# A change to a kernel

A Trainium2 kernel in raw Bass. Each change is traced through the code before it is run; then its result is given, and at the end why.

## The inputs

From the reference program:

~~~python
kernel_name = 'mk_flamingo_gated_d1_seqx_r8_4a3878'
~~~

The reference program's inputs, by name, type and shape:

~~~text
x: float32 [16, 128, 128]
ctx_1024: float32 [16, 128, 128]
g_xattn: float32 [1]
g_ffn: float32 [1]
L0_xattn_Wq: float32 [128, 128]
L0_xattn_bq: float32 [128]
L0_xattn_Wk: float32 [128, 128]
L0_xattn_bk: float32 [128]
L0_xattn_Wv: float32 [128, 128]
L0_xattn_bv: float32 [128]
L0_xattn_Wo: float32 [128, 128]
L0_xattn_bo: float32 [128]
L0_ffn_gate_w: float32 [128, 8]
L0_ffn_gate_b: float32 [8]
L0_ffn_w1: float32 [8, 128, 512]
L0_ffn_b1: float32 [8, 512]
L0_ffn_w2: float32 [8, 512, 128]
L0_ffn_b2: float32 [8, 128]
~~~

## The kernel

This version passes the check below. Parts that the changes do not touch are left out, as marked.

~~~python
import numpy as np
import concourse.bass as bass
from concourse import mybir
from contextlib import ExitStack
SEQS, QLEN, D = 16, 128, 128
HEADS, HD = 16, 8
EXPERTS, HID = 8, 512
TOKENS = SEQS * QLEN
P = 128
CHUNK = 4
CT = CHUNK * QLEN
CHUNKS = SEQS // CHUNK
PAIRS = HEADS // 2
TERMS = 6
SLOTS = 8
HALVES = 2
ROWS = 64
RING = 2
NPART = 3
VW = HD + 1
VZ = 2 * VW
HC = HID // P
CAP = TOKENS + P
TILES = TOKENS // P + EXPERTS - 1
XW = D + EXPERTS
RW = 144
SCALE_AT, SHIFT_AT, TOKEN_AT = XW, XW + 1, XW + 2
WROW = HID + HC * D + HC
WARM = 10
EPS = 1e-5
GROUP = CHUNK
GROUPS = SEQS // GROUP
EARLY = -(-((SEQS - GROUP) * QLEN - EXPERTS * (P - 1)) // P)
LATE = TILES - EARLY
FIRST_PACK = (("wk", D), ("bk", 1), ("wq", D), ("bq", 1), ("ident", P), ("bv", 1))
VALUE_PACK = (("wv", D),)
LATE_PACK = (("wo", D), ("wog", EXPERTS), ("gate_w", EXPERTS), ("centre", P), ("wo_rows", D), ("bo_col", 1),
             ("expert_no", EXPERTS), ("region", EXPERTS), ("upto", EXPERTS * EXPERTS), ("tiles_no", TILES),
             ("token_no", SEQS), ("spare", RW))
HALF_PACK = (("identb", P), ("before", P))
ROW_PACK = (("bo", D), ("bog", EXPERTS), ("gate_b", EXPERTS), ("gates", 2))
TERM_PARTS = {"q": (0, 1, 2, 0, 1, 0), "k": (0, 0, 0, 1, 1, 2)}
def build(nc, io):
    fp32, bf16 = mybir.dt.float32, mybir.dt.bfloat16
    i32, u32 = mybir.dt.int32, mybir.dt.uint32
    ALU, ACT, AX = mybir.AluOpType, mybir.ActivationFunctionType, mybir.AxisListType
    ds = bass.ds
    rows_dram = nc.dram_tensor("rows_dram", [EXPERTS * CAP + P, RW], fp32, kind="Internal").ap()
    with ExitStack() as ctx:
        def sb(name, shape, dt=fp32):
            return ctx.enter_context(nc.sbuf_tensor(name, shape, dt))
        def sem(name):
            return ctx.enter_context(nc.semaphore(name))
# ... lines 54 to 56 left out
        def field(pack, fields, name, width=None):
            at = 0
            for n, w in fields:
                if n == name:
                    return packs[pack][:, at:at + (width or w)]
                at += w
        wk, bk, wq, bq, ident, bv = (field("first", FIRST_PACK, n) for n, _ in FIRST_PACK)
        wv = field("value", VALUE_PACK, "wv")
        wox = field("late", LATE_PACK, "wo", XW)
        (_, wog, gate_w, centre, wo_rows, bo_col, expert_no, region, upto, tiles_no, token_no, spare) = (
            field("late", LATE_PACK, n) for n, _ in LATE_PACK)
        upto = upto.rearrange("p (e f) -> p e f", e=EXPERTS)
        token_no = token_no.bitcast(i32)
        identb, before = (field("half", HALF_PACK, n) for n, _ in HALF_PACK)
        box = field("row", ROW_PACK, "bo", XW)
        _, bog, gate_b, gate_in = (field("row", ROW_PACK, n) for n, _ in ROW_PACK)
        gates = sb("gates", [P, 2])
# ... lines 74 to 76 left out
        b2g = sb("b2g", [P, EXPERTS, D])
        x = sb("x", [P, SEQS, XW])
        routed = sb("routed", [P, SEQS, RW])
# ... lines 80 to 90 left out
        stack = {n: sb(f"{n}_stack", [P, CHUNKS, PAIRS, CT], bf16) for n in "qk"}
# ... lines 92 to 112 left out
        done = sb("done", [P, EXPERTS + 1])
        tab8 = sb("tab8", [P, EXPERTS, EXPERTS])
        past = sb("past", [P, LATE, EXPERTS])
        tile_e, tile_r, tile_at = (sb(n, [P, LATE]) for n in ("tile_e", "tile_r", "tile_at"))
        first_at = sb("first_at", [P, 1])
        tab = sb("tab", [1, 2 * TILES], i32)
        pad_rows = sb("pad_rows", [1, EXPERTS], i32)
        R = 6
        assert EARLY < R
        spaces = {n: stack[n][:, 0:3, :, :].rearrange("p c g t -> p (c g t)").bitcast(fp32) for n in "qk"}
        used = {"q": 0, "k": 0}
        def take(n, place_):
            used[place_] += n
            assert used[place_] <= spaces[place_].shape[-1]
            return spaces[place_][:, used[place_] - n:used[place_]]
        wexp = sb("wexp", [P, EXPERTS, WROW])
        w1cur = [take(HID + HC, "q") for u in range(R)]
        rows = [take(RW, "q") for u in range(R)]
        scaled = [take(D, "q") for u in range(R)]
        rowsT = [take(P, "q") for u in range(R)]
        hidT = [take(HC * P, "k").rearrange("p (c t) -> p c t", c=HC) for u in range(R)]
        result = [take(D, "k") for u in range(R)]
        pairs = [ctx.enter_context(nc.psum_tensor(f"pair{i}", [P, 2 * CT], fp32)) for i in range(3)]
        act_bank, dve_bank = (ctx.enter_context(nc.psum_tensor(f"bank{i}", [P, CT], fp32)) for i in (6, 7))
        bank = [pair[:, k * CT:(k + 1) * CT] for pair in pairs for k in range(2)]
# ... lines 138 to 144 left out
        ranks = dve_bank[:, 424:424 + (GROUP + 1) * EXPERTS].rearrange("p (t e) -> p t e", e=EXPERTS)
# ... lines 146 to 152 left out
        s_gates, s_spare = sem("gates_ready"), sem("spare_stored")
# ... lines 154 to 172 left out
            "gate_logits_shifted", "gate_exp_ready", "choice_ready", "earlier_choices_summed", "ranks_ready",
            "row_places_ready"))
        s_scat, s_scat_last = sem("first_rows_scattered"), sem("last_rows_scattered")
        s_taba, s_tabb, s_padrow, s_pad = (sem(n) for n in ("early_table_ready", "late_table_ready", "pad_rows_ready", "pads_stored"))
        s_tile = [sem(f"tile_loaded_{u}") for u in range(R)]
        s_out = [sem(f"result_stored_{u}") for u in range(R)]
        s_wexp, s_b2g, s_w1 = sem("expert_weights_loaded"), sem("b2_gated"), sem("w1_in_place")
        s_z, s_tt, s_ttc, s_up, s_ra, s_rv, s_down, s_xb2, s_res = (sem(n) for n in (
            "rows_scaled", "rows_transposed", "rowsT_ready", "hidden_ready", "relu_by_act", "relu_by_dve",
            "expert_out_ready", "rows_with_b2_ready", "result_ready"))
        class Order:
            def __init__(self, eng, s):
                self.eng, self.sem, self.n = eng, s, 0
            def after(self, ins):
                self.n += 1
                ins.then_inc(self.sem, 1)
                self.eng.wait_ge(self.sem, self.n)
        def wait(eng, s, value):
            if value > 0:
                eng.wait_ge(s, value)
        def chunk(c):
            return slice(c * CHUNK, (c + 1) * CHUNK)
        def tok(u):
            return slice(u * QLEN, (u + 1) * QLEN)
        def seq_of(n):
            return n // CHUNK, tok(n % CHUNK)
        ALL_STACK = 16 * TERMS
        LAG_MT, LAG_S2, LAG_PV, LAG_HT = 1, 2, 3, 4
        STEPS = SEQS + LAG_HT
        FRONT_K, FRONT_Q, FRONT_G = {1: 2, 4: 3}, {2: 2, 5: 3}, {3: 2, 6: 3}
        MOMENTS = {8: 0, 12: 1, 16: 2}
        CHOOSE, WEIGH, PLACE = {9: 0, 13: 1, 17: 2}, {9: 0, 13: 1, 17: 2}, {10: 0, 14: 1, 18: 2}
        def items(n):
            return [n - lag if 0 <= n - lag < SEQS else None for lag in (0, LAG_MT, LAG_S2, LAG_PV, LAG_HT)]
# ... lines 207 to 221 left out
        def front_bank(n, c):
            if c < 2:
                return bank[{"k": (0, 3), "q": (2, 5)}[n][c]]
            return bank[2 * home[n, c, 0]]
        def turned_bank(c):
            return bank[(1, 4)[c]] if c < 2 else bank[2 * home["k", c, 0] + 1]
        def value_bank(c):
            return bank[(6, 7)[c]] if c < 2 else bank[2 * home["q", c, 0] + 1]
        def group(g):
            return slice(g * GROUP, (g + 1) * GROUP)
        def pad(eng, e):
            first = eng.value_load(pad_rows[0:1, e:e + 1], min_val=0, max_val=EXPERTS * CAP)
            eng.dma_start(rows_dram[ds(first, P), :], spare).then_inc(s_pad, 16)
        def out_place(t):
            if t < EARLY - 1:
                return bank[6][:, t * D:(t + 1) * D]
            return bank[5 + (t - EARLY + 1) % 2][:, 0:D]
        PADS_SP = 5
        block = ctx.enter_context(nc.Block())
        @block.sync
        def _(sp):
            def load_x(c):
                sp.dma_start(x[:, chunk(c), 0:D], io["x"][:, chunk(c), :]).then_inc(s_xin[c], 16)
            def load_ctx(c):
                sp.dma_start(ctxT[:, c * CT:(c + 1) * CT], io["ctxT"][:, c * CT:(c + 1) * CT]).then_inc(s_cin[c], 16)
            def slots(c):
                zeros = io["zeros"].to_broadcast([2 * HD, PAIRS * CT])
                for n, slot, source in (("k", 6, io["minus"]), ("k", 7, zeros), ("q", 6, zeros), ("q", 7, zeros)):
                    sp.dma_start(stack[n][slot:P:SLOTS, c].rearrange("r g t -> r (g t)"), source).then_inc(s_slots[c], 16)
            def fill(n, c, k):
                if k == 0:
                    sp.wait_ge(s_high[n], c + 1)
                elif k == 1 and c == 0:
                    sp.wait_ge(s_mid[n], 1)
# ... lines 256 to 260 left out
            def fill_lower(n, c):
                fill(n, c, 1)
                fill(n, c, 2)
# ... lines 264 to 284 left out
            for m in range(SEQS):
                c, u = seq_of(m)
                sp.wait_ge(s_mtc, m + 1)
                sp.dma_start(qst[6:P:32, c, :, u], nmaxT[m % 2][:, :]).then_inc(s_mrow[m % 4], 16)
                if m in later:
                    later[m]()
                if m == 11:
                    sp.dma_start(b2g[:, :, :].rearrange("p e d -> p (e d)"), io["b2"].to_broadcast([P, EXPERTS * D])).then_inc(s_b2, 16)
                    sp.wait_ge(s_late, 16)
                    sp.dma_start(rows_dram[EXPERTS * CAP:EXPERTS * CAP + P, :], spare).then_inc(s_spare, 16)
                if m >= SEQS - EXPERTS:
                    e = m - (SEQS - EXPERTS)
                    sp.dma_start(wexp[:, e, :], io["wexp"][e * P:(e + 1) * P, :]).then_inc(s_wexp, 16)
            def load_tile(t):
                first = sp.value_load(tab[0:1, TILES + t:TILES + t + 1], min_val=0, max_val=EXPERTS * CAP)
                wait(sp, s_out[t % R], 16 * (t // R))
                sp.dma_start(rows[t % R], rows_dram[ds(first, P), :]).then_inc(s_tile[t % R], 16)
            sp.wait_ge(s_taba, 1)
            sp.wait_ge(s_scat, 16 * (SEQS - GROUP))
            for t in range(EARLY):
                load_tile(t)
            sp.wait_ge(s_padrow, 1)
            for e in range(PADS_SP):
                pad(sp, e)
            sp.wait_ge(s_tabb, 1)
            sp.wait_ge(s_spare, 16)
            sp.wait_ge(s_pad, 16 * EXPERTS)
            sp.wait_ge(s_scat_last, 16 * GROUP)
            for t in range(EARLY, TILES):
                load_tile(t)
            for u in range(R):
                sp.wait_ge(s_out[u], 16 * len(range(u, TILES, R)))
        @block.gpsimd
        def _(pool):
            order = Order(pool, s_pool)
            G = nc.gpsimd
# ... lines 321 to 325 left out
            def powers(c):
                pool.wait_ge(s_veps, c + 1)
                order.after(G.tensor_tensor(rstd[:, chunk(c)], veps[:, chunk(c)], power[:, chunk(c)], ALU.pow))
                order.after(G.tensor_tensor(shift[:, chunk(c)], mv[:, chunk(c), 0], rstd[:, chunk(c)], ALU.mult))
                order.after(G.tensor_scalar(shift[:, chunk(c)], shift[:, chunk(c)], -1.0, 0.0, ALU.mult, ALU.add))
                G.tensor_tensor(std[:, chunk(c)], veps[:, chunk(c)], rstd[:, chunk(c)], ALU.mult).then_inc(s_shift1, 1)
            def normalise(c):
                wait(pool, s_xt, c - RING + 1)
# ... lines 334 to 353 left out
            def powers2(g):
                pool.wait_ge(s_veps2, g + 1)
                G.tensor_tensor(rstd2[:, group(g)], veps2[:, group(g)], power[:, group(g)], ALU.pow).then_inc(s_rstd2, 1)
# ... lines 357 to 364 left out
            def scatter(seqs):
                for t in seqs:
                    pool.wait_ge(s_routed, t // GROUP + 1)
                    pool.indirect_dma_start(rows_dram, bass.IndirectOffsetOnAxis(ap=rowpos[:, t:t + 1], axis=0),
                                            routed[:, t, :], None).then_inc(s_scat if t < SEQS - GROUP else s_scat_last, 16)
# ... lines 370 to 377 left out
            for n in range(SEQS):
# ... lines 379 to 411 left out
                elif n == 14:
                    sum_earlier(2)
            pool.wait_ge(s_b2, 16)
            scatter((4, 5, 6))
            powers2(2)
            scatter((7,))
            G.tensor_scalar(b2g[:, :, :].rearrange("p e d -> p (e d)"), b2g[:, :, :].rearrange("p e d -> p (e d)"),
                            gates[:, 1:2], 0.0, ALU.mult, ALU.add).then_inc(s_b2g, 1)
            sum_earlier(3)
            scatter((8, 9, 10, 11))
            powers2(3)
            scatter((12, 13, 14, 15))
            for t in range(TILES):
                pool.wait_ge(s_res, t + 1)
                pool.indirect_dma_start(io["out"], bass.IndirectOffsetOnAxis(
                    ap=rows[t % R][:, TOKEN_AT:TOKEN_AT + 1].bitcast(u32), axis=0), result[t % R], None,
                    bounds_check=TOKENS - 1, oob_is_err=False).then_inc(s_out[t % R], 16)
        @block.scalar
        def _(act):
            A = nc.scalar.activation
            act.dma_start(packs["first"][:, :], io["first"]).then_inc(s_first, 16)
            act.dma_start(ctxT[:, 0:CT], io["ctxT"][:, 0:CT]).then_inc(s_cin[0], 16)
            act.wait_ge(s_ones, 1)
            A(junk[:, :], onesb[:, 0:1], ACT.Exp)
            act.dma_start(packs["value"][:, :], io["value"]).then_inc(s_wv, 16)
            act.dma_start(packs["late"][:, :], io["late"]).then_inc(s_late, 16)
            act.dma_start(packs["row"][:, :], io["row"].to_broadcast([P, packs["row"].shape[1]])).then_inc(s_row, 16)
            act.dma_start(packs["half"][:, :], io["half"]).then_inc(s_half, 16)
            act.wait_ge(s_first, 16)
            def high(n, c):
# ... lines 442 to 446 left out
            def middle(n):
                act.wait_ge(s_rest[n], 1)
                A(part[n][0][:, 1, :], rest[n][0][:, :], ACT.Copy).then_inc(s_mid[n], 1)
            def turn_out(c):
                act.wait_ge(s_xt, c + 1)
                wait(act, s_xg, c - RING + 1)
                A(xnT[c % RING][:, :], turned_bank(c), ACT.Copy).then_inc(s_xtc, 1)
# ... lines 454 to 488 left out
            def gate_exp(g):
                act.wait_ge(s_shift, g + 1)
                A(escore[:, group(g), :], shifted[:, group(g), :], ACT.Exp).then_inc(s_gexp, 1)
            for n in range(STEPS):
# ... lines 493 to 520 left out
                if n in CHOOSE:
                    gate_exp(CHOOSE[n])
            def copy_w1(t):
                e = act.value_load(tab[0:1, t:t + 1], min_val=0, max_val=EXPERTS - 1)
                A(w1cur[t % R], wexp[:, ds(e, 1), HC * D:WROW].rearrange("p a w -> p (a w)"), ACT.Copy).then_inc(s_w1, 1)
            def scale_rows(t):
                act.wait_ge(s_tile[t % R], 16 * (t // R + 1))
                wait(act, s_tt, t - R + 1)
                A(scaled[t % R], rows[t % R][:, 0:D], ACT.Identity, bias=rows[t % R][:, SHIFT_AT:SHIFT_AT + 1],
                  scale=rows[t % R][:, SCALE_AT:SCALE_AT + 1]).then_inc(s_z, 1)
            def turn_rows(t):
                act.wait_ge(s_tt, t + 1)
                wait(act, s_up, t - R + 1)
                A(rowsT[t % R], bank[0][:, 0:P], ACT.Copy).then_inc(s_ttc, 1)
            def relu(t):
                act.wait_ge(s_up, t + 1)
                wait(act, s_down, t - R + 1)
                for c in range(HC if t < EARLY else HC - 1):
                    ins = A(hidT[t % R][:, c, :], bank[1 + t % 2][:, c * P:(c + 1) * P], ACT.Relu,
                            bias=w1cur[t % R][:, HID + c:HID + c + 1])
                ins.then_inc(s_ra, 1)
            act.wait_ge(s_taba, 1)
            act.wait_ge(s_wexp, 16 * EXPERTS)
            for t in range(EARLY):
                copy_w1(t)
            gate_exp(GROUPS - 1)
            act.wait_ge(s_padrow, 1)
            for e in range(PADS_SP, EXPERTS):
                pad(act, e)
            scale_rows(0)
            for t in range(TILES + 1):
                if t + 1 < TILES:
                    scale_rows(t + 1)
                if t < TILES:
                    turn_rows(t)
                if t >= 1:
                    relu(t - 1)
        @block.vector
        def _(dve):
            order = Order(dve, s_chain)
            V = nc.vector
            V.memset(onesb[:, :], 1.0).then_inc(s_ones, 1)
            V.memset(qst[:, 0].rearrange("p g t -> p (g t)").bitcast(fp32), 0.0).then_inc(s_clear["q"], 1)
            for g in range(GROUPS):
                V.memset(chosenb[g][:, GROUP, :], 0.0)
            V.memset(done[:, EXPERTS:EXPERTS + 1], 0.0)
            V.memset(routed[:, :, SCALE_AT:RW], 0.0)
            def first_stats(c):
                dve.wait_ge(s_xin[c], 16)
                for b in range(c * CHUNK, (c + 1) * CHUNK):
                    ins = V.bn_stats(stats[:, b, :], x[:, b, 0:D])
                order.after(ins)
                for b in range(c * CHUNK, (c + 1) * CHUNK):
                    ins = V.bn_aggr(mv[:, b, :], stats[:, b, :])
                order.after(ins)
                V.tensor_scalar(veps[:, chunk(c)], mv[:, chunk(c), 1], EPS, None, ALU.add).then_inc(s_veps, 1)
            def take_rest(n, c):
                dve.wait_ge(s_high[n], c + 1)
                wait(dve, s_low[n], c - RING + 1)
                V.scalar_tensor_tensor(out=rest[n][c % RING][:, :], in0=front_bank(n, c), scalar=bk if n == "k" else bq,
                                       in1=part[n][c % RING][:, 0, :], op0=ALU.add, op1=ALU.subtract).then_inc(s_rest[n], 1)
            def low_part(n):
                dve.wait_ge(s_mid[n], 1)
                V.tensor_tensor(part[n][0][:, 2, :], rest[n][0][:, :], part[n][0][:, 1, :], ALU.subtract).then_inc(s_low[n], 1)
            def x_gate(c, where):
                V.tensor_tensor(x[:, chunk(c), D:XW], where.rearrange("p (t e) -> p t e", e=EXPERTS),
                                std[:, chunk(c)].unsqueeze(2).to_broadcast([P, CHUNK, EXPERTS]), ALU.mult).then_inc(s_xg, 1)
# ... lines 588 to 599 left out
            first_stats(3)
            take_rest("q", 1)
            dve.wait_ge(s_late, 16)
            V.tensor_copy(routed[:, :, TOKEN_AT:TOKEN_AT + 1].bitcast(i32).rearrange("p t o -> p (t o)"), token_no)
            dve.wait_ge(s_gwp, 1)
            V.tensor_copy(gwc[:, :], bank[1][:, 0:EXPERTS]).then_inc(s_gwc, 1)
            dve.wait_ge(s_gox, 1)
# ... lines 607 to 614 left out
            def maxima(q, t):
                if t == 0:
                    wait(dve, s_nm, q - 1)
                dve.wait_ge(s_s1, HALVES * q + t + 1)
                V.reduce_max(smax[q % 2][:, :, CHUNK * t:CHUNK * (t + 1)],
                             pairs[home["score", q, t]][:, :].rearrange("p (h g k) -> p h g k", h=2, g=CHUNK), axis=AX.X)\
                    .then_inc(s_mx, 1)
            def moments(j):
                dve.wait_ge(s_x1, j + 1)
                V.bn_stats(stats2[:, j, :], routed[:, j, 0:D]).then_inc(s_st2, 1)
            def gather_moments(j):
                dve.wait_ge(s_st2, j + 1)
                V.bn_aggr(mv2[:, j, :], stats2[:, j, :]).then_inc(s_ag2, 1)
            def second_veps(g):
                dve.wait_ge(s_ag2, GROUP * (g + 1))
                V.tensor_scalar(veps2[:, group(g)], mv2[:, group(g), 1], EPS, None, ALU.add).then_inc(s_veps2, 1)
            GE = [P, GROUP, EXPERTS]
            def wide(a):
                return a.unsqueeze(2).to_broadcast(GE)
            def all_rows(a):
                return a.unsqueeze(1).to_broadcast(GE)
# ... lines 636 to 670 left out
            def to_places(g):
                of = group(g)
                order.after(V.tensor_tensor(hit[:, of, :], ranks[:, 0:GROUP, :], all_rows(region), ALU.add))
                if g == GROUPS - 1:
                    V.tensor_tensor(pad_rows[:, :], region[0:1, :], ranks[0:1, GROUP, :], ALU.add).then_inc(s_padrow, 1)
                if g >= GROUPS - 2:
                    V.tensor_scalar(count_i[:, :], ranks[:, GROUP, :], float(P - 1 if g == GROUPS - 1 else 0), None, ALU.add)
                order.after(V.tensor_tensor(hit[:, of, :], hit[:, of, :], chosenb[g][:, 0:GROUP, :], ALU.mult))
                order.after(V.reduce_sum(place[:, of], hit[:, of, :], axis=AX.X))
                V.tensor_copy(rowpos[:, of], place[:, of]).then_inc(s_routed, 1)
            E88 = [P, EXPERTS, EXPERTS]
            def past_ends(tiles, of_each):
                shape = [P, tiles, EXPERTS]
                order.after(V.tensor_tensor(tab8[:, :, :], upto, of_each.unsqueeze(1).to_broadcast(E88), ALU.mult))
                order.after(V.reduce_sum(ends[:, :], tab8[:, :, :], axis=AX.X))
                order.after(V.tensor_tensor(past[:, 0:tiles, :], ends[:, :].unsqueeze(1).to_broadcast(shape),
                                            tiles_no[:, 0:tiles].unsqueeze(2).to_broadcast(shape), ALU.is_le))
                order.after(V.reduce_sum(tile_e[:, 0:tiles], past[:, 0:tiles, :], axis=AX.X))
                order.after(V.tensor_tensor(past[:, 0:tiles, :], past[:, 0:tiles, :],
                                            adjust[:, :].unsqueeze(1).to_broadcast(shape), ALU.mult))
                order.after(V.reduce_sum(tile_r[:, 0:tiles], past[:, 0:tiles, :], axis=AX.X))
            def early_table():
                order.after(V.tensor_scalar(count_i[:, :], count_i[:, :], 7, None, ALU.arith_shift_right))
                order.after(V.tensor_copy(full[:, :], count_i[:, :]))
                order.after(V.tensor_scalar(adjust[:, :], full[:, :], -float(P), float(CAP), ALU.mult, ALU.add))
                past_ends(EARLY, full[:, :])
                V.tensor_scalar(tab[:, 0:EARLY], tile_e[0:1, 0:EARLY], float(EXPERTS - 1), None, ALU.min)
                V.scalar_tensor_tensor(out=tab[:, TILES:TILES + EARLY], in0=tiles_no[0:1, 0:EARLY], scalar=float(P),
                                       in1=tile_r[0:1, 0:EARLY], op0=ALU.mult, op1=ALU.add).then_inc(s_taba, 1)
                order.after(V.tensor_tensor(behind[:, :], full[:, :], ends[:, :], ALU.subtract))
                order.after(V.tensor_scalar(behind[:, :], behind[:, :], float(EARLY), 0.0, ALU.add, ALU.max))
                order.after(V.tensor_tensor(done[:, 0:EXPERTS], behind[:, :], full[:, :], ALU.min))
                order.after(V.tensor_tensor(behind[:, :], done[:, 1:EXPERTS + 1], done[:, 0:EXPERTS], ALU.subtract))
                V.tensor_scalar(first_at[:, :], done[:, 0:1], float(P), None, ALU.mult)
            def late_table():
                order.after(V.tensor_scalar(count_i[:, :], count_i[:, :], 7, None, ALU.arith_shift_right))
                order.after(V.tensor_copy(left[:, :], count_i[:, :]))
                order.after(V.tensor_tensor(left[:, :], left[:, :], done[:, 0:EXPERTS], ALU.subtract))
                order.after(V.tensor_tensor(adjust[:, :], behind[:, :], left[:, :], ALU.subtract))
                order.after(V.tensor_scalar(adjust[:, :], adjust[:, :], float(P), float(CAP), ALU.mult, ALU.add))
                past_ends(LATE, left[:, :])
                order.after(V.tensor_scalar(tile_at[:, :], tiles_no[:, 0:LATE], float(P), first_at[:, 0:1], ALU.mult, ALU.add))
                order.after(V.tensor_tensor(tile_r[:, :], tile_at[:, :], tile_r[:, :], ALU.add))
                V.tensor_scalar(tab[:, EARLY:TILES], tile_e[0:1, :], float(EXPERTS - 1), None, ALU.min)
                V.tensor_scalar(tab[:, TILES + EARLY:2 * TILES], tile_r[0:1, :], float(EXPERTS * CAP), None, ALU.min)\
                 .then_inc(s_tabb, 1)
            for n in range(STEPS):
                q, m, s, v, h = items(n)
                j = n - LAG_HT - 1
# ... lines 720 to 764 left out
            weigh(GROUPS - 1)
            dve.wait_ge(s_rank, GROUPS)
            to_places(GROUPS - 1)
            late_table()
            def copy_w1(t):
                e = dve.value_load(tab[0:1, t:t + 1], min_val=0, max_val=EXPERTS - 1)
                wait(dve, s_up, t - R + 1)
                wait(dve, s_ra, t - R + 1)
                V.tensor_copy(w1cur[t % R], wexp[:, ds(e, 1), HC * D:WROW].rearrange("p a w -> p (a w)")).then_inc(s_w1, 1)
            def add_b2(t):
                e = dve.value_load(tab[0:1, t:t + 1], min_val=0, max_val=EXPERTS - 1)
                dve.wait_ge(s_tile[t % R], 16 * (t // R + 1))
                wait(dve, s_out[t % R], 16 * (t // R))
                V.tensor_tensor(result[t % R], rows[t % R][:, 0:D], b2g[:, ds(e, 1), :].rearrange("p a d -> p (a d)"), ALU.add)\
                 .then_inc(s_xb2, 1)
            def relu(t):
                dve.wait_ge(s_up, t + 1)
                dve.wait_ge(s_w1, t + 1)
                c = HC - 1
                V.tensor_scalar(hidT[t % R][:, c, :], bank[3 + t % 2][:, 0:P], w1cur[t % R][:, HID + c:HID + c + 1], 0.0,
                                ALU.add, ALU.max).then_inc(s_rv, 1)
            def add_out(t):
                dve.wait_ge(s_down, max(t + 1, EARLY - 1))
                dve.wait_ge(s_xb2, t + 1)
                V.scalar_tensor_tensor(out=result[t % R], in0=out_place(t), scalar=gates[:, 1:2], in1=result[t % R],
                                       op0=ALU.mult, op1=ALU.add).then_inc(s_res, 1)
            dve.wait_ge(s_tabb, 1)
            dve.wait_ge(s_b2g, 1)
            dve.wait_ge(s_w1, EARLY)
            copy_w1(EARLY)
            for t in range(EARLY):
                add_b2(t)
            for t in range(EARLY):
                add_out(t)
            for t in range(EARLY, TILES + 2):
                if t + 1 < TILES:
                    copy_w1(t + 1)
                if t < TILES:
                    add_b2(t)
                if EARLY <= t - 1 < TILES:
                    relu(t - 1)
                if EARLY <= t - 2 < TILES:
                    add_out(t - 2)
        @block.tensor
        def _(pe):
            M, T = nc.tensor.matmul, nc.tensor.transpose
            def project_k(c):
                pe.wait_ge(s_cin[c], 16)
                M(front_bank("k", c), wk, ctxT[:, c * CT:(c + 1) * CT], start=True, stop=True).then_inc(s_proj["k"], 1)
            def turn_x(c):
                for t in range(CHUNK):
                    ins = T(turned_bank(c)[:, t * P:(t + 1) * P], xn[c % RING][:, t, :], ident)
                ins.then_inc(s_xt, 1)
            def project_q(c):
                pe.wait_ge(s_xtc, c + 1)
                M(front_bank("q", c), wq, xnT[c % RING][:, :], start=True, stop=True).then_inc(s_proj["q"], 1)
            def project_v(c):
                for b in range(CHUNK):
# ... lines 823 to 853 left out
            def rows64(hp):
                return slice(ROWS * hp, ROWS * (hp + 1))
# ... lines 856 to 972 left out
            def turn_rows(t):
                pe.wait_ge(s_z, t + 1)
                wait(pe, s_ttc, t)
                T(bank[0][:, 0:P], scaled[t % R], ident).then_inc(s_tt, 1)
            def up(t):
                pe.wait_ge(s_ttc, t + 1)
                pe.wait_ge(s_w1, t + 1)
                wait(pe, s_ra, t - 1)
                wait(pe, s_rv, t - 1 - EARLY)
                for c in range(HC):
                    out = bank[1 + t % 2][:, c * P:(c + 1) * P] if t < EARLY or c < HC - 1 else bank[3 + t % 2][:, 0:P]
                    ins = M(out, w1cur[t % R][:, c * P:(c + 1) * P], rowsT[t % R], start=True, stop=True)
                ins.then_inc(s_up, 1)
            def down(t):
                e = pe.value_load(tab[0:1, t:t + 1], min_val=0, max_val=EXPERTS - 1)
                if t >= EARLY:
                    pe.wait_ge(s_res, t - 1)
                    pe.wait_ge(s_rv, t - EARLY + 1)
                pe.wait_ge(s_ra, t + 1)
                for c in range(HC):
                    ins = M(out_place(t), hidT[t % R][:, c, :], wexp[:, ds(e, 1), c * D:(c + 1) * D].rearrange("p a d -> p (a d)"),
                            start=c == 0, stop=c == HC - 1)
                ins.then_inc(s_down, 1)
            for t in range(TILES + 2):
                if t == EARLY:
                    pe.wait_ge(s_tabb, 1)
                if t < TILES:
                    turn_rows(t)
                if 1 <= t < TILES + 1:
                    up(t - 1)
                if t >= 2:
                    down(t - 2)
def kernel(x, ctx_1024, g_xattn, g_ffn, L0_xattn_Wq, L0_xattn_bq, L0_xattn_Wk, L0_xattn_bk, L0_xattn_Wv, L0_xattn_bv,
           L0_xattn_Wo, L0_xattn_bo, L0_ffn_gate_w, L0_ffn_gate_b, L0_ffn_w1, L0_ffn_b1, L0_ffn_w2, L0_ffn_b2):
    import concourse.bacc as bacc
    from concourse.bass_utils import run_bass_kernel_spmd
    import ml_dtypes
    a = {k: np.asarray(v) for k, v in dict(
        x=x, ctx=ctx_1024, wq=L0_xattn_Wq, bq=L0_xattn_bq, wk=L0_xattn_Wk, bk=L0_xattn_bk, wv=L0_xattn_Wv,
        bv=L0_xattn_bv, wo=L0_xattn_Wo, bo=L0_xattn_bo, gw=L0_ffn_gate_w, gb=L0_ffn_gate_b, w1=L0_ffn_w1,
        b1=L0_ffn_b1, w2=L0_ffn_w2, b2=L0_ffn_b2, gx=g_xattn, gf=g_ffn).items()}
    def by_parity(w):
        return w.reshape(PAIRS, 2, HD, -1).transpose(1, 2, 0, 3).reshape(D, -1)
    f, e = np.float32, np.arange(EXPERTS)
    spare = np.zeros((P, RW), f)
    spare[:, TOKEN_AT] = np.full(P, TOKENS, np.int32).view(f)
    minus = np.zeros((2 * HD, PAIRS * CT), ml_dtypes.bfloat16)
    minus[0:2 * HD:4] = -1
    values = {
        "wq": by_parity(a["wq"]).T, "wk": by_parity(a["wk"]).T, "wv": a["wv"].T, "wo": a["wo"].T,
        "wog": np.zeros((D, EXPERTS), f), "wo_rows": a["wo"], "bo_col": a["bo"][:, None], "bog": np.zeros((1, EXPERTS), f),
        "centre": (np.eye(D) - np.full((D, D), 1 / D)).astype(f),
        "bq": by_parity(a["bq"]), "bk": by_parity(a["bk"]), "bv": a["bv"][:, None], "bo": a["bo"][None],
        "gates": np.concatenate([a["gx"], a["gf"]])[None], "gate_w": a["gw"], "gate_b": a["gb"][None],
        "ident": np.eye(P, dtype=f), "identb": np.eye(P, dtype=ml_dtypes.bfloat16),
        "before": np.triu(np.ones((P, P)), 1).astype(ml_dtypes.bfloat16),
        "expert_no": np.tile(e.astype(f), (P, 1)), "region": np.tile((e * CAP).astype(f), (P, 1)),
        "upto": np.tile((e[None, :] <= e[:, None]).astype(f).reshape(1, -1), (P, 1)),
        "tiles_no": np.tile(np.arange(TILES, dtype=f), (P, 1)),
        "token_no": (np.arange(SEQS)[None, :] * P + np.arange(P)[:, None]).astype(np.int32).view(f),
        "spare": spare,
    }
    arrays = {
        **{n: np.concatenate([values[k] for k, _ in fields], axis=1)
           for n, fields in (("first", FIRST_PACK), ("value", VALUE_PACK), ("late", LATE_PACK), ("half", HALF_PACK), ("row", ROW_PACK))},
        "zeros": np.zeros((1, PAIRS * CT), ml_dtypes.bfloat16), "minus": minus, "b2": a["b2"].reshape(1, -1),
        "x": a["x"].transpose(1, 0, 2), "ctxT": a["ctx"].transpose(2, 0, 1).reshape(D, TOKENS),
        "wexp": np.concatenate([a["w2"].reshape(EXPERTS, HC, P, D).transpose(0, 2, 1, 3).reshape(EXPERTS, P, HC * D), a["w1"],
                                a["b1"].reshape(EXPERTS, HC, P).transpose(0, 2, 1)], axis=2).reshape(EXPERTS * P, WROW),
    }
    nc = bacc.Bacc("TRN2", target_bir_lowering=False, num_devices=1)
    io, feed = {}, {}
    for name, v in arrays.items():
        v = np.ascontiguousarray(v)
        feed[f"in_{name}"] = v
        io[name] = nc.dram_tensor(f"in_{name}", v.shape, mybir.dt.from_np(v.dtype), kind="ExternalInput").ap()
    io["out"] = nc.dram_tensor("out", [TOKENS, D], mybir.dt.float32, kind="ExternalOutput").ap()
    build(nc, io)
    r = run_bass_kernel_spmd(nc, [feed], core_ids=[0])
    return r.results[0]["out"].reshape(SEQS, QLEN, D)
~~~

## The check

Each version is built for the chip and then run in the instruction-level simulator with its race detector on. The run must end, and the outputs must be finite and agree with the reference within bounds. A version can fail by a data race, a semaphore race, a deadlock, NaN or inf, wrong values, a read of memory that it has not written, or a refusal by the build. The simulator fills memory that was never written with NaN and refuses most reads of bytes that still belong to an earlier tile. The race detector takes semaphore waits and drains, with what follows from them, as order. Queue order serves between TensorE's matmuls and transposes, except in the row-tile case below; on another engine it does not order a compute instruction's write after an earlier compute instruction's read, whatever the distance. It also counts as data races, when nothing orders them, two engines on one PSUM bank and 32-partition quadrant, reads included; two matmuls from different row tiles of one tiling mode into one bank and quadrant; and two Pool instructions in which different Q7 cores both read or both write the same 16 partitions, the cores being counted from each operand's start partition. A wait on an engine's compute instruction covers its earlier compute instructions. Most reads of SBUF or PSUM bytes last written under another tensor's name are refused, padding included.

## Change 1, to the kernel above

~~~diff
--- before.py
+++ after.py
@@ -36,7 +36,7 @@
 VALUE_PACK = (("wv", D),)
 LATE_PACK = (("wo", D), ("wog", EXPERTS), ("gate_w", EXPERTS), ("centre", P), ("wo_rows", D), ("bo_col", 1),
              ("expert_no", EXPERTS), ("region", EXPERTS), ("upto", EXPERTS * EXPERTS), ("tiles_no", TILES),
-             ("token_no", SEQS), ("spare", RW))
+             ("token_no", SEQS), ("row_no", 1), ("spare", RW))
 HALF_PACK = (("identb", P), ("before", P))
 ROW_PACK = (("bo", D), ("bog", EXPERTS), ("gate_b", EXPERTS), ("gates", 2))
 TERM_PARTS = {"q": (0, 1, 2, 0, 1, 0), "k": (0, 0, 0, 1, 1, 2)}
@@ -63,10 +63,9 @@
         wk, bk, wq, bq, ident, bv = (field("first", FIRST_PACK, n) for n, _ in FIRST_PACK)
         wv = field("value", VALUE_PACK, "wv")
         wox = field("late", LATE_PACK, "wo", XW)
-        (_, wog, gate_w, centre, wo_rows, bo_col, expert_no, region, upto, tiles_no, token_no, spare) = (
+        (_, wog, gate_w, centre, wo_rows, bo_col, expert_no, region, upto, tiles_no, token_no, row_no, spare) = (
             field("late", LATE_PACK, n) for n, _ in LATE_PACK)
         upto = upto.rearrange("p (e f) -> p e f", e=EXPERTS)
-        token_no = token_no.bitcast(i32)
         identb, before = (field("half", HALF_PACK, n) for n, _ in HALF_PACK)
         box = field("row", ROW_PACK, "bo", XW)
         _, bog, gate_b, gate_in = (field("row", ROW_PACK, n) for n, _ in ROW_PACK)
@@ -113,13 +112,15 @@
         done = sb("done", [P, EXPERTS + 1])
         tab8 = sb("tab8", [P, EXPERTS, EXPERTS])
         past = sb("past", [P, LATE, EXPERTS])
-        tile_e, tile_r, tile_at = (sb(n, [P, LATE]) for n in ("tile_e", "tile_r", "tile_at"))
+        tile_e, tile_r, tile_at, tile_end = (sb(n, [P, LATE]) for n in ("tile_e", "tile_r", "tile_at", "tile_end"))
+        limit, limit_step = sb("limit", [P, EXPERTS + 1]), sb("limit_step", [P, EXPERTS])
+        again, token = (sb(n, [P, TILES], i32) for n in ("again", "token"))
+        past_limit = sb("past_limit", [P, LATE, EXPERTS])
         first_at = sb("first_at", [P, 1])
         tab = sb("tab", [1, 2 * TILES], i32)
-        pad_rows = sb("pad_rows", [1, EXPERTS], i32)
-        R = 6
+        R, LOADS = 6, 12
         assert EARLY < R
-        spaces = {n: stack[n][:, 0:3, :, :].rearrange("p c g t -> p (c g t)").bitcast(fp32) for n in "qk"}
+        spaces = {n: stack[n][:, :, :, :].rearrange("p c g t -> p (c g t)").bitcast(fp32) for n in "qk"}
         used = {"q": 0, "k": 0}
         def take(n, place_):
             used[place_] += n
@@ -127,11 +128,11 @@
             return spaces[place_][:, used[place_] - n:used[place_]]
         wexp = sb("wexp", [P, EXPERTS, WROW])
         w1cur = [take(HID + HC, "q") for u in range(R)]
-        rows = [take(RW, "q") for u in range(R)]
+        rows = [take(RW, "q") for t in range(TILES)]
         scaled = [take(D, "q") for u in range(R)]
         rowsT = [take(P, "q") for u in range(R)]
         hidT = [take(HC * P, "k").rearrange("p (c t) -> p c t", c=HC) for u in range(R)]
-        result = [take(D, "k") for u in range(R)]
+        result = [take(D, "k") for t in range(TILES)]
         pairs = [ctx.enter_context(nc.psum_tensor(f"pair{i}", [P, 2 * CT], fp32)) for i in range(3)]
         act_bank, dve_bank = (ctx.enter_context(nc.psum_tensor(f"bank{i}", [P, CT], fp32)) for i in (6, 7))
         bank = [pair[:, k * CT:(k + 1) * CT] for pair in pairs for k in range(2)]
@@ -173,9 +174,10 @@
             "gate_logits_shifted", "gate_exp_ready", "choice_ready", "earlier_choices_summed", "ranks_ready",
             "row_places_ready"))
         s_scat, s_scat_last = sem("first_rows_scattered"), sem("last_rows_scattered")
-        s_taba, s_tabb, s_padrow, s_pad = (sem(n) for n in ("early_table_ready", "late_table_ready", "pad_rows_ready", "pads_stored"))
-        s_tile = [sem(f"tile_loaded_{u}") for u in range(R)]
-        s_out = [sem(f"result_stored_{u}") for u in range(R)]
+        s_again = sem("rows_read_again_marked")
+        s_taba, s_tabb = sem("early_table_ready"), sem("late_table_ready")
+        s_tile = [sem(f"tile_loaded_{u}") for u in range(LOADS)]
+        s_out = sem("results_stored")
         s_wexp, s_b2g, s_w1 = sem("expert_weights_loaded"), sem("b2_gated"), sem("w1_in_place")
         s_z, s_tt, s_ttc, s_up, s_ra, s_rv, s_down, s_xb2, s_res = (sem(n) for n in (
             "rows_scaled", "rows_transposed", "rowsT_ready", "hidden_ready", "relu_by_act", "relu_by_dve",
@@ -229,14 +231,10 @@
             return bank[(6, 7)[c]] if c < 2 else bank[2 * home["q", c, 0] + 1]
         def group(g):
             return slice(g * GROUP, (g + 1) * GROUP)
-        def pad(eng, e):
-            first = eng.value_load(pad_rows[0:1, e:e + 1], min_val=0, max_val=EXPERTS * CAP)
-            eng.dma_start(rows_dram[ds(first, P), :], spare).then_inc(s_pad, 16)
         def out_place(t):
             if t < EARLY - 1:
                 return bank[6][:, t * D:(t + 1) * D]
             return bank[5 + (t - EARLY + 1) % 2][:, 0:D]
-        PADS_SP = 5
         block = ctx.enter_context(nc.Block())
         @block.sync
         def _(sp):
@@ -291,29 +289,26 @@
                 if m == 11:
                     sp.dma_start(b2g[:, :, :].rearrange("p e d -> p (e d)"), io["b2"].to_broadcast([P, EXPERTS * D])).then_inc(s_b2, 16)
                     sp.wait_ge(s_late, 16)
+                    fronts = rows_dram[0:EXPERTS * CAP, :].rearrange("(e r) w -> r e w", r=CAP)[0:P]
+                    sp.dma_start(fronts, spare.unsqueeze(1).to_broadcast([P, EXPERTS, RW])).then_inc(s_spare, 16)
                     sp.dma_start(rows_dram[EXPERTS * CAP:EXPERTS * CAP + P, :], spare).then_inc(s_spare, 16)
                 if m >= SEQS - EXPERTS:
                     e = m - (SEQS - EXPERTS)
                     sp.dma_start(wexp[:, e, :], io["wexp"][e * P:(e + 1) * P, :]).then_inc(s_wexp, 16)
             def load_tile(t):
                 first = sp.value_load(tab[0:1, TILES + t:TILES + t + 1], min_val=0, max_val=EXPERTS * CAP)
-                wait(sp, s_out[t % R], 16 * (t // R))
-                sp.dma_start(rows[t % R], rows_dram[ds(first, P), :]).then_inc(s_tile[t % R], 16)
+                wait(sp, s_z, t - LOADS + 1)
+                sp.dma_start(rows[t], rows_dram[ds(first, P), :]).then_inc(s_tile[t % LOADS], 16)
             sp.wait_ge(s_taba, 1)
             sp.wait_ge(s_scat, 16 * (SEQS - GROUP))
             for t in range(EARLY):
                 load_tile(t)
-            sp.wait_ge(s_padrow, 1)
-            for e in range(PADS_SP):
-                pad(sp, e)
             sp.wait_ge(s_tabb, 1)
-            sp.wait_ge(s_spare, 16)
-            sp.wait_ge(s_pad, 16 * EXPERTS)
+            sp.wait_ge(s_spare, 32)
             sp.wait_ge(s_scat_last, 16 * GROUP)
             for t in range(EARLY, TILES):
                 load_tile(t)
-            for u in range(R):
-                sp.wait_ge(s_out[u], 16 * len(range(u, TILES, R)))
+            sp.wait_ge(s_out, 16 * TILES)
         @block.gpsimd
         def _(pool):
             order = Order(pool, s_pool)
@@ -422,10 +417,13 @@
             powers2(3)
             scatter((12, 13, 14, 15))
             for t in range(TILES):
+                if t == EARLY - 1:
+                    pool.wait_ge(s_again, 1)
+                pool.wait_ge(s_tile[t % LOADS], 16 * (t // LOADS + 1))
+                order.after(G.tensor_tensor(token[:, t:t + 1], rows[t][:, TOKEN_AT:TOKEN_AT + 1].bitcast(i32), again[:, t:t + 1], ALU.add))
                 pool.wait_ge(s_res, t + 1)
-                pool.indirect_dma_start(io["out"], bass.IndirectOffsetOnAxis(
-                    ap=rows[t % R][:, TOKEN_AT:TOKEN_AT + 1].bitcast(u32), axis=0), result[t % R], None,
-                    bounds_check=TOKENS - 1, oob_is_err=False).then_inc(s_out[t % R], 16)
+                pool.indirect_dma_start(io["out"], bass.IndirectOffsetOnAxis(ap=token[:, t:t + 1].bitcast(u32), axis=0), result[t], None,
+                                        bounds_check=TOKENS - 1, oob_is_err=False).then_inc(s_out, 16)
         @block.scalar
         def _(act):
             A = nc.scalar.activation
@@ -524,10 +522,10 @@
                 e = act.value_load(tab[0:1, t:t + 1], min_val=0, max_val=EXPERTS - 1)
                 A(w1cur[t % R], wexp[:, ds(e, 1), HC * D:WROW].rearrange("p a w -> p (a w)"), ACT.Copy).then_inc(s_w1, 1)
             def scale_rows(t):
-                act.wait_ge(s_tile[t % R], 16 * (t // R + 1))
+                act.wait_ge(s_tile[t % LOADS], 16 * (t // LOADS + 1))
                 wait(act, s_tt, t - R + 1)
-                A(scaled[t % R], rows[t % R][:, 0:D], ACT.Identity, bias=rows[t % R][:, SHIFT_AT:SHIFT_AT + 1],
-                  scale=rows[t % R][:, SCALE_AT:SCALE_AT + 1]).then_inc(s_z, 1)
+                A(scaled[t % R], rows[t][:, 0:D], ACT.Identity, bias=rows[t][:, SHIFT_AT:SHIFT_AT + 1],
+                  scale=rows[t][:, SCALE_AT:SCALE_AT + 1]).then_inc(s_z, 1)
             def turn_rows(t):
                 act.wait_ge(s_tt, t + 1)
                 wait(act, s_up, t - R + 1)
@@ -543,18 +541,17 @@
             act.wait_ge(s_wexp, 16 * EXPERTS)
             for t in range(EARLY):
                 copy_w1(t)
-            gate_exp(GROUPS - 1)
-            act.wait_ge(s_padrow, 1)
-            for e in range(PADS_SP, EXPERTS):
-                pad(act, e)
-            scale_rows(0)
-            for t in range(TILES + 1):
-                if t + 1 < TILES:
-                    scale_rows(t + 1)
-                if t < TILES:
-                    turn_rows(t)
-                if t >= 1:
-                    relu(t - 1)
+                if t == 1:
+                    gate_exp(GROUPS - 1)
+            for first, last in ((0, EARLY), (EARLY, TILES)):
+                scale_rows(first)
+                for t in range(first, last + 1):
+                    if t + 1 < last:
+                        scale_rows(t + 1)
+                    if t < last:
+                        turn_rows(t)
+                    if t > first:
+                        relu(t - 1)
         @block.vector
         def _(dve):
             order = Order(dve, s_chain)
@@ -564,6 +561,8 @@
             for g in range(GROUPS):
                 V.memset(chosenb[g][:, GROUP, :], 0.0)
             V.memset(done[:, EXPERTS:EXPERTS + 1], 0.0)
+            V.memset(again[:, 0:EARLY], 0)
+            V.memset(limit[:, EXPERTS:EXPERTS + 1], float(EXPERTS * CAP + P))
             V.memset(routed[:, :, SCALE_AT:RW], 0.0)
             def first_stats(c):
                 dve.wait_ge(s_xin[c], 16)
@@ -600,7 +599,7 @@
             first_stats(3)
             take_rest("q", 1)
             dve.wait_ge(s_late, 16)
-            V.tensor_copy(routed[:, :, TOKEN_AT:TOKEN_AT + 1].bitcast(i32).rearrange("p t o -> p (t o)"), token_no)
+            V.tensor_copy(routed[:, :, TOKEN_AT].bitcast(i32), token_no.bitcast(i32))
             dve.wait_ge(s_gwp, 1)
             V.tensor_copy(gwc[:, :], bank[1][:, 0:EXPERTS]).then_inc(s_gwc, 1)
             dve.wait_ge(s_gox, 1)
@@ -672,7 +671,7 @@
                 of = group(g)
                 order.after(V.tensor_tensor(hit[:, of, :], ranks[:, 0:GROUP, :], all_rows(region), ALU.add))
                 if g == GROUPS - 1:
-                    V.tensor_tensor(pad_rows[:, :], region[0:1, :], ranks[0:1, GROUP, :], ALU.add).then_inc(s_padrow, 1)
+                    V.tensor_tensor(limit[:, 0:EXPERTS], region, ranks[:, GROUP, :], ALU.add)
                 if g >= GROUPS - 2:
                     V.tensor_scalar(count_i[:, :], ranks[:, GROUP, :], float(P - 1 if g == GROUPS - 1 else 0), None, ALU.add)
                 order.after(V.tensor_tensor(hit[:, of, :], hit[:, of, :], chosenb[g][:, 0:GROUP, :], ALU.mult))
@@ -686,6 +685,8 @@
                 order.after(V.tensor_tensor(past[:, 0:tiles, :], ends[:, :].unsqueeze(1).to_broadcast(shape),
                                             tiles_no[:, 0:tiles].unsqueeze(2).to_broadcast(shape), ALU.is_le))
                 order.after(V.reduce_sum(tile_e[:, 0:tiles], past[:, 0:tiles, :], axis=AX.X))
+                if tiles == LATE:
+                    V.tensor_tensor(past_limit[:, :, :], past[:, :, :], limit_step[:, :].unsqueeze(1).to_broadcast(shape), ALU.mult)
                 order.after(V.tensor_tensor(past[:, 0:tiles, :], past[:, 0:tiles, :],
                                             adjust[:, :].unsqueeze(1).to_broadcast(shape), ALU.mult))
                 order.after(V.reduce_sum(tile_r[:, 0:tiles], past[:, 0:tiles, :], axis=AX.X))
@@ -695,14 +696,15 @@
                 order.after(V.tensor_scalar(adjust[:, :], full[:, :], -float(P), float(CAP), ALU.mult, ALU.add))
                 past_ends(EARLY, full[:, :])
                 V.tensor_scalar(tab[:, 0:EARLY], tile_e[0:1, 0:EARLY], float(EXPERTS - 1), None, ALU.min)
-                V.scalar_tensor_tensor(out=tab[:, TILES:TILES + EARLY], in0=tiles_no[0:1, 0:EARLY], scalar=float(P),
-                                       in1=tile_r[0:1, 0:EARLY], op0=ALU.mult, op1=ALU.add).then_inc(s_taba, 1)
+                order.after(V.tensor_scalar(tile_at[:, 0:EARLY], tiles_no[:, 0:EARLY], float(P), float(P), ALU.mult, ALU.add))
+                V.tensor_tensor(tab[:, TILES:TILES + EARLY], tile_at[0:1, 0:EARLY], tile_r[0:1, 0:EARLY], ALU.add).then_inc(s_taba, 1)
                 order.after(V.tensor_tensor(behind[:, :], full[:, :], ends[:, :], ALU.subtract))
                 order.after(V.tensor_scalar(behind[:, :], behind[:, :], float(EARLY), 0.0, ALU.add, ALU.max))
                 order.after(V.tensor_tensor(done[:, 0:EXPERTS], behind[:, :], full[:, :], ALU.min))
                 order.after(V.tensor_tensor(behind[:, :], done[:, 1:EXPERTS + 1], done[:, 0:EXPERTS], ALU.subtract))
-                V.tensor_scalar(first_at[:, :], done[:, 0:1], float(P), None, ALU.mult)
+                V.tensor_scalar(first_at[:, :], done[:, 0:1], float(P), float(P), ALU.mult, ALU.add)
             def late_table():
+                V.tensor_tensor(limit_step[:, :], limit[:, 1:EXPERTS + 1], limit[:, 0:EXPERTS], ALU.subtract)
                 order.after(V.tensor_scalar(count_i[:, :], count_i[:, :], 7, None, ALU.arith_shift_right))
                 order.after(V.tensor_copy(left[:, :], count_i[:, :]))
                 order.after(V.tensor_tensor(left[:, :], left[:, :], done[:, 0:EXPERTS], ALU.subtract))
@@ -711,9 +713,12 @@
                 past_ends(LATE, left[:, :])
                 order.after(V.tensor_scalar(tile_at[:, :], tiles_no[:, 0:LATE], float(P), first_at[:, 0:1], ALU.mult, ALU.add))
                 order.after(V.tensor_tensor(tile_r[:, :], tile_at[:, :], tile_r[:, :], ALU.add))
+                order.after(V.reduce_sum(tile_end[:, :], past_limit[:, :, :], axis=AX.X))
+                order.after(V.tensor_scalar(tile_end[:, :], tile_end[:, :], limit[:, 0:1], -float(P), ALU.add, ALU.add))
                 V.tensor_scalar(tab[:, EARLY:TILES], tile_e[0:1, :], float(EXPERTS - 1), None, ALU.min)
-                V.tensor_scalar(tab[:, TILES + EARLY:2 * TILES], tile_r[0:1, :], float(EXPERTS * CAP), None, ALU.min)\
-                 .then_inc(s_tabb, 1)
+                V.tensor_tensor(tab[:, TILES + EARLY:2 * TILES], tile_r[0:1, :], tile_end[0:1, :], ALU.min).then_inc(s_tabb, 1)
+                order.after(V.tensor_tensor(tile_r[:, :], tile_r[:, :], tile_end[:, :], ALU.subtract))
+                V.tensor_scalar(again[:, EARLY:TILES], tile_r[:, :], row_no, float(TOKENS), ALU.is_gt, ALU.mult).then_inc(s_again, 1)
             for n in range(STEPS):
                 q, m, s, v, h = items(n)
                 j = n - LAG_HT - 1
@@ -766,16 +771,14 @@
             dve.wait_ge(s_rank, GROUPS)
             to_places(GROUPS - 1)
             late_table()
-            def copy_w1(t):
+            def with_expert(t, copy):
                 e = dve.value_load(tab[0:1, t:t + 1], min_val=0, max_val=EXPERTS - 1)
-                wait(dve, s_up, t - R + 1)
-                wait(dve, s_ra, t - R + 1)
-                V.tensor_copy(w1cur[t % R], wexp[:, ds(e, 1), HC * D:WROW].rearrange("p a w -> p (a w)")).then_inc(s_w1, 1)
-            def add_b2(t):
-                e = dve.value_load(tab[0:1, t:t + 1], min_val=0, max_val=EXPERTS - 1)
-                dve.wait_ge(s_tile[t % R], 16 * (t // R + 1))
-                wait(dve, s_out[t % R], 16 * (t // R))
-                V.tensor_tensor(result[t % R], rows[t % R][:, 0:D], b2g[:, ds(e, 1), :].rearrange("p a d -> p (a d)"), ALU.add)\
+                if copy:
+                    wait(dve, s_up, t - R + 1)
+                    wait(dve, s_ra, t - R + 1)
+                    V.tensor_copy(w1cur[t % R], wexp[:, ds(e, 1), HC * D:WROW].rearrange("p a w -> p (a w)")).then_inc(s_w1, 1)
+                dve.wait_ge(s_tile[t % LOADS], 16 * (t // LOADS + 1))
+                V.tensor_tensor(result[t], rows[t][:, 0:D], b2g[:, ds(e, 1), :].rearrange("p a d -> p (a d)"), ALU.add)\
                  .then_inc(s_xb2, 1)
             def relu(t):
                 dve.wait_ge(s_up, t + 1)
@@ -786,25 +789,22 @@
             def add_out(t):
                 dve.wait_ge(s_down, max(t + 1, EARLY - 1))
                 dve.wait_ge(s_xb2, t + 1)
-                V.scalar_tensor_tensor(out=result[t % R], in0=out_place(t), scalar=gates[:, 1:2], in1=result[t % R],
+                V.scalar_tensor_tensor(out=result[t], in0=out_place(t), scalar=gates[:, 1:2], in1=result[t],
                                        op0=ALU.mult, op1=ALU.add).then_inc(s_res, 1)
             dve.wait_ge(s_tabb, 1)
             dve.wait_ge(s_b2g, 1)
             dve.wait_ge(s_w1, EARLY)
-            copy_w1(EARLY)
             for t in range(EARLY):
-                add_b2(t)
+                with_expert(t, False)
             for t in range(EARLY):
                 add_out(t)
-            for t in range(EARLY, TILES + 2):
-                if t + 1 < TILES:
-                    copy_w1(t + 1)
+            for t in range(EARLY, TILES + 3):
                 if t < TILES:
-                    add_b2(t)
-                if EARLY <= t - 1 < TILES:
-                    relu(t - 1)
+                    with_expert(t, True)
                 if EARLY <= t - 2 < TILES:
-                    add_out(t - 2)
+                    relu(t - 2)
+                if EARLY <= t - 3 < TILES:
+                    add_out(t - 3)
         @block.tensor
         def _(pe):
             M, T = nc.tensor.matmul, nc.tensor.transpose
@@ -993,15 +993,16 @@
                     ins = M(out_place(t), hidT[t % R][:, c, :], wexp[:, ds(e, 1), c * D:(c + 1) * D].rearrange("p a d -> p (a d)"),
                             start=c == 0, stop=c == HC - 1)
                 ins.then_inc(s_down, 1)
-            for t in range(TILES + 2):
-                if t == EARLY:
+            for first, last in ((0, EARLY), (EARLY, TILES)):
+                for t in range(first, last + 2):
+                    if t < last:
+                        turn_rows(t)
+                    if first < t <= last:
+                        up(t - 1)
+                    if t >= first + 2:
+                        down(t - 2)
+                if first == 0:
                     pe.wait_ge(s_tabb, 1)
-                if t < TILES:
-                    turn_rows(t)
-                if 1 <= t < TILES + 1:
-                    up(t - 1)
-                if t >= 2:
-                    down(t - 2)
 def kernel(x, ctx_1024, g_xattn, g_ffn, L0_xattn_Wq, L0_xattn_bq, L0_xattn_Wk, L0_xattn_bk, L0_xattn_Wv, L0_xattn_bv,
            L0_xattn_Wo, L0_xattn_bo, L0_ffn_gate_w, L0_ffn_gate_b, L0_ffn_w1, L0_ffn_b1, L0_ffn_w2, L0_ffn_b2):
     import concourse.bacc as bacc
@@ -1026,11 +1027,11 @@
         "gates": np.concatenate([a["gx"], a["gf"]])[None], "gate_w": a["gw"], "gate_b": a["gb"][None],
         "ident": np.eye(P, dtype=f), "identb": np.eye(P, dtype=ml_dtypes.bfloat16),
         "before": np.triu(np.ones((P, P)), 1).astype(ml_dtypes.bfloat16),
-        "expert_no": np.tile(e.astype(f), (P, 1)), "region": np.tile((e * CAP).astype(f), (P, 1)),
+        "expert_no": np.tile(e.astype(f), (P, 1)), "region": np.tile((e * CAP + P).astype(f), (P, 1)),
         "upto": np.tile((e[None, :] <= e[:, None]).astype(f).reshape(1, -1), (P, 1)),
         "tiles_no": np.tile(np.arange(TILES, dtype=f), (P, 1)),
         "token_no": (np.arange(SEQS)[None, :] * P + np.arange(P)[:, None]).astype(np.int32).view(f),
-        "spare": spare,
+        "row_no": np.arange(P, dtype=f)[:, None], "spare": spare,
     }
     arrays = {
         **{n: np.concatenate([values[k] for k, _ in fields], axis=1)
~~~

### Trace

1. Hunks in order.
- `LATE_PACK` gains `row_no` (width 1); `token_no` is bitcast at its use.
- New SBUF tensors `tile_end`, `limit`, `limit_step`, `again`, `token`, `past_limit`; `pad_rows` goes; `spaces` covers all four chunks of `stack`.
- `rows` and `result` get one buffer per tile.
- `s_again` is new, `s_tile` has 12 slots, `s_out` is single; `pad`, `s_pad`, `s_padrow` go.
- SP writes `spare` at the front of each expert's region; `load_tile` waits on `s_z`.
- Pool forms `token` from `rows[t]` and `again`.
- ScalarE and TensorE loops split at `EARLY`; `gate_exp(3)` moves.
- VectorE: memsets of `again` and `limit`, an added instruction in `past_ends`, new table arithmetic, `with_expert`, longer lags.
- Host: `region` becomes `e * CAP + P`.

2. Constants. CAP = 2176, TILES = 23, EARLY = ceil((1536 − 1016)/128) = 5, LATE = 18, WROW = 1028.

3. Space in `spaces`. Each holds 4·8·512 bf16 = 8192 fp32. "q": 6·516 + 23·144 + 6·128 + 6·128 = 3096 + 3312 + 1536 = 7944. "k": 6·512 + 23·128 = 6016. Both asserts hold.

4. Which buffers now lie in chunk 3 (from fp32 offset 6144)? In "k" none, since 6016 < 6144. In "q", `rows[21]` spans 6120 to 6264, `rows[22]` to 6408, `scaled` 6408 to 7176, `rowsT` 7176 to 7944. Before the change chunk 3 was untouched. `rows[21]` and `rows[22]` load after `s_tabb`. `scaled[0]` is written by `scale_rows(0)`, which follows `gate_exp(3)` and its `act.wait_ge(s_shift, 4)`. TensorE's reads of `stack["q"]` chunk 3 sit in `scores` and `shifted_scores`, and the `s_shift` increment sits in `choose`; these lines are left out, so this is not decided here.

5. The added instruction in `past_ends` and its neighbours, for `tiles == LATE`:
- `order.after(V.tensor_tensor(past[...], ends..., tiles_no..., ALU.is_le))` writes `past`.
- `order.after(V.reduce_sum(tile_e..., past...))` reads it, and the engine waits for its completion.
- New: `V.tensor_tensor(past_limit[:, :, :], past[:, :, :], limit_step..., ALU.mult)` reads `past`. It has no `order.after` and no `then_inc`.
- `order.after(V.tensor_tensor(past[:, 0:tiles, :], past[:, 0:tiles, :], adjust..., ALU.mult))` writes all of `past`, [128, 18, 8].

Are the new instruction's inputs ready? `past` is covered by the wait after `is_le`. `limit_step` is written first in `late_table` and covered by the wait on the next `order.after`, as a wait covers earlier instructions. `limit[:, 0:8]` from `to_places(3)` and the memset of `limit[:, 8]` are covered by the `order.after` calls that follow them. All reads are ordered.

Is the write of `past` ordered after the new read? The last wait before the new instruction is on the `reduce_sum`, which precedes it. `Order.after` attaches its wait after the writing instruction, so that wait comes once the write has already been issued. Nothing stands between the read and the write. The check states that on an engine other than TensorE queue order does not order a write after an earlier read. In the passing code the only separate reader before this write was the `reduce_sum`, and it was wrapped in `order.after`. The read of `past` and the overwrite by the next instruction are unordered: a data race, in `late_table`, independent of data and schedule.

6. Other new VectorE pairs. In `late_table`, `V.tensor_tensor(tab[:, TILES + EARLY:2 * TILES], tile_r[0:1, :], tile_end[0:1, :], ALU.min).then_inc(s_tabb, 1)` reads `tile_r`. The next instruction, `order.after(V.tensor_tensor(tile_r[:, :], tile_r[:, :], tile_end[:, :], ALU.subtract))`, writes `tile_r`. VectorE waits on `s_tabb` only after `late_table` returns. This is a second write after an unordered read, on partition 0. `tile_at[:, 0:5]` is read for `tab` in `early_table` and rewritten in `late_table`, with many `order.after` waits between, which cover it. `past_limit` is read by a `reduce_sum` after several waits. `again[:, 5:23]` reads `tile_r` after its wait.

7. Could the build stop earlier? The `fronts` DMA is [128, 8, 144] with a source repeated eight times; the Trainium skill, "DMA: Bandwidth & Descriptors", allows a repeating source, and each destination row `e·2176 + r` is named once. The Pool add has int32 inputs and output; the Trainium skill, "GPSIMD Engine Reference", describes that form as an exact integer add. The `again` instruction uses one fp32 pointer scalar `row_no` and an immediate, all starting at partition 0. No operand is found illegal.

8. DRAM accesses. Front rows are `e·2176 + 0..127`; scatters go to `region + rank`, at `e·2176 + 128` and above, at most row `e·2176 + 2175`. They are disjoint. Early tiles read only full tiles from `128·t + 128 + tile_r`, after `s_scat` ≥ 192. Late tiles follow `s_spare` ≥ 32, the sum of both DMAs, and `s_scat_last` ≥ 64. A partial last tile is clamped to `limit[e] − 128`, so it reads written rows or front padding. Surplus tiles have `tile_end` = 17536 − 128 = 17408, the spare block, last row 17535 of 17536.

9. Semaphore `s_tile`. Tile 12 shares slot 0 with tile 0; `wait(sp, s_z, 1)` orders its issue after `scale_rows(0)`, which waited for 16. Tile 22 uses slot 10, SP waits `s_z` ≥ 11, consumers wait 32. The waits of VectorE and Pool for 16 on slot 0 are not ordered before tile 12's increments by that line, but the value 16 was already reached through tile 0. A semaphore report there would come after `s_tabb`, later than step 5.

10. `again[:, 0:5]`. The memset is read by Pool at t = 0 after `s_tile[0]`, which follows `sp.wait_ge(s_taba, 1)`, a later VectorE instruction. Pool waits on `s_again` at t = 4, before column 5 is read. Ordered.

11. Deadlock. `gate_exp(3)` now follows `copy_w1(1)`; `copy_w1(2..4)` hold no wait of their own and follow it. In the late loop VectorE at t = 5, 6 copies `w1cur`; t = 6 waits `s_up` ≥ 1, already met. `relu(5)` at t = 7 needs `up(5)`, which needs `s_w1` ≥ 6, given at t = 5. `add_out(5)` at t = 8 needs `down(5)`, which needs `s_res` ≥ 4 and `s_rv` ≥ 1. TensorE issues `up(7)` (`s_w1` ≥ 8, `s_rv` ≥ 1, both from t = 7) before `down(6)` (`s_rv` ≥ 2, t = 8). At t = 9, `relu(7)` needs `up(7)`, available. The last trip t = 25 runs `add_out(22)`. No cycle appears.

12. Weighing. The certain fault met first is the unordered read of `past` by the `past_limit` instruction followed by the in-place write of `past` (step 5). The `tile_r` pair (step 6) follows in the same function. The chunk 3 overlap of step 4 is undecided and would be a race too. The forecast is that the version builds and fails by a data race in `late_table`.

Verdict before the run: it fails with a data race (chance of passing: 4 in 100).

### Result

The version failed with a data race.

~~~text
RaceCondition: Single-core race (core 0)
WRITE(tile_r) without proper synchronization with prior op READ(tile_r) which is DVE instruction #333, but this WRITE is only synchronized with DVE instructions through #331.
Prior Instruction I-2226 : DVE TensorTensor out=[dt.int32@tab_set+28:[[46, 1], [1, 18]]] in=[dt.float32@tile_r_set:[[18, 1], [1, 18]], dt.float32@tile_end_set:[[18, 1], [1, 18]]] op=AluOpType.min  update:S[late_table_ready]++1
Current Instruction I-2227 : DVE TensorTensor out=[dt.float32@tile_r_set:[[18, 128], [1, 18]]] in=[dt.float32@tile_r_set:[[18, 128], [1, 18]], dt.float32@tile_end_set:[[18, 128], [1, 18]]] op=AluOpType.subtract  update:S[dve_own_order]++1
~~~

## Trying a fix

Step 6 found this fault: #333 (I-2226) reads tile_r for the s_tabb increment, I-2227 overwrites it, and DVE's waits reach only #331. A repair can wait for #333; s_tabb serves. Step 5's past_limit read needs the same cure and is mended by order.after.

~~~diff
--- before.py
+++ after.py
@@ -687,5 +687,6 @@
                 order.after(V.reduce_sum(tile_e[:, 0:tiles], past[:, 0:tiles, :], axis=AX.X))
                 if tiles == LATE:
-                    V.tensor_tensor(past_limit[:, :, :], past[:, :, :], limit_step[:, :].unsqueeze(1).to_broadcast(shape), ALU.mult)
+                    order.after(V.tensor_tensor(past_limit[:, :, :], past[:, :, :],
+                                                limit_step[:, :].unsqueeze(1).to_broadcast(shape), ALU.mult))
                 order.after(V.tensor_tensor(past[:, 0:tiles, :], past[:, 0:tiles, :],
                                             adjust[:, :].unsqueeze(1).to_broadcast(shape), ALU.mult))
@@ -718,4 +719,5 @@
                 V.tensor_scalar(tab[:, EARLY:TILES], tile_e[0:1, :], float(EXPERTS - 1), None, ALU.min)
                 V.tensor_tensor(tab[:, TILES + EARLY:2 * TILES], tile_r[0:1, :], tile_end[0:1, :], ALU.min).then_inc(s_tabb, 1)
+                dve.wait_ge(s_tabb, 1)
                 order.after(V.tensor_tensor(tile_r[:, :], tile_r[:, :], tile_end[:, :], ALU.subtract))
                 V.tensor_scalar(again[:, EARLY:TILES], tile_r[:, :], row_no, float(TOKENS), ALU.is_gt, ALU.mult).then_inc(s_again, 1)
~~~

The wait on s_tabb puts the tile_r overwrite after its read, and the added order.after does so for past. Both wait on increments already issued, so neither can deadlock. The unprinted reads of stack["q"] chunk 3 likely precede the last s_shift increment, which scaled[0] follows. The late loop's buffers, banks and counts trace as ordered. The remaining risk is a fault that this race hid in left-out lines or in the tile arithmetic; a pass is the likelier end. Chance of passing: 84 in 100.

The patched version passed the check.

The pass shows that the check finds no further fault in the patched version; it was not run on a chip. The wait on `s_tabb` cures that race. "needs the same cure" is false of the check: the `past` pair comes first in program order, yet the run reported `tile_r`. The `past_limit` hunk may add more order than needed. The forecast's "likely" on chunk 3 guesses at left-out lines.

## Why change 1 failed

The deciding rule comes from the check: on VectorE, queue order does not put a write after an earlier read. `order.after` places its wait behind the instruction it wraps, so it does not hold that instruction back from the reader in front of it.

Before the change the minimum that signals `s_tabb` was the last instruction of `late_table`. Nothing overwrote `tile_r` after it, and `dve.wait_ge(s_tabb, 1)` followed once the function had returned.

The Trainium skill, "VectorE: DVE Perf Modes", measures stale reads after a write between consecutive instructions. That is the opposite order of events, so harm on a chip from a write after a read is unsettled here.

The trace in hindsight. The trace's forecast rested on the wrong pair; step 6 found the reported `tile_r` race but ranked it second.

Step 5, "a data race, in `late_table`, independent of data and schedule", and step 12, "The certain fault met first", are false as statements about the check. The `past` pair precedes the `tile_r` pair and was not reported. The printed rule does not explain this; likely the identical access patterns of the read and the write matter (not run). The patched version orders the pair, so its pass does not test it.

Step 4 rested on left-out lines. The patched version keeps the chunk 3 overlap and the `s_tile` reuse of step 9, which settles both for the simulator only.

To carry over. When an instruction on any engine but TensorE reads a tensor and is not wrapped in `order.after`, check whether any later instruction on that engine overwrites what it read before a wait covers the reader. A wait on the reader's own semaphore serves, and so does a wait on a later compute instruction of that engine.
